# A change to a kernel

A Trainium2 kernel in raw Bass. Each change is traced through the code before it is run; then its result is given, and at the end why.

## The inputs

From the reference program:

~~~python
kernel_name = 'mk_flamingo_gated_d2_seqx_r8_4fc3f5'
~~~

The reference program's inputs, by name, type and shape:

~~~text
x: float32 [16, 128, 128]
ctx_1024: float32 [16, 120, 128]
g_xattn: float32 [2]
g_ffn: float32 [2]
L0_xattn_Wq: float32 [128, 128]
L0_xattn_bq: float32 [128]
L0_xattn_Wk: float32 [128, 128]
L0_xattn_bk: float32 [128]
L0_xattn_Wv: float32 [128, 128]
L0_xattn_bv: float32 [128]
L0_xattn_Wo: float32 [128, 128]
L0_xattn_bo: float32 [128]
L0_ffn_norm_scale: float32 [128]
L0_ffn_wg: float32 [128, 16]
L0_ffn_bg: float32 [16]
L0_ffn_w1: float32 [16, 128, 256]
L0_ffn_b1: float32 [16, 256]
L0_ffn_w2: float32 [16, 128, 128]
L0_ffn_b2: float32 [16, 128]
L1_xattn_Wq: float32 [128, 128]
L1_xattn_bq: float32 [128]
L1_xattn_Wk: float32 [128, 128]
L1_xattn_bk: float32 [128]
L1_xattn_Wv: float32 [128, 128]
L1_xattn_bv: float32 [128]
L1_ffn_W_exp: float32 [128, 512]
L1_ffn_b_exp: float32 [512]
L1_ffn_up_weights: float32 [9, 256, 2, 2]
L1_ffn_up_bias: float32 [512]
L1_ffn_down_weights: float32 [9, 256, 2, 2]
L1_ffn_W_con: float32 [512, 128]
L1_ffn_b_con: float32 [128]
L1_ffn_down_bias: float32 [128]
~~~

## The kernel

This version passes the check below. Parts that the changes do not touch are left out, as marked.

~~~python
from contextlib import ExitStack
import numpy as np
import concourse.bass as bass
from concourse import mybir
F32 = mybir.dt.float32
F32R = mybir.dt.float32r
ALU = mybir.AluOpType
ACT = mybir.ActivationFunctionType
AX = mybir.AxisListType
P = 128
GB = 4
LIMIT = 7.0
# ... lines 13 to 15 left out
class Own:
    def __init__(self, eng, sem):
        self.eng, self.sem, self.n, self.base = eng, sem, 0, 0
    def then_wait(self, ins):
        ins.then_inc(self.sem, 1)
        self.n += 1
        self.eng.wait_ge(self.sem, self.base + self.n)
    def mark(self, ins):
        ins.then_inc(self.sem, 1)
        self.n += 1
    def wait(self):
        self.eng.wait_ge(self.sem, self.base + self.n)
def flamingo_layers(nc, a, out):
    NT, NB, D = a["x"].shape
    M = a["ctx_1024"].shape[2]
    E = a["L0_ffn_wg"].shape[1]
    HD = 8
    H = D // HD
    HG = 4
    HR = H // HG
    G = NB // GB
    GT = GB * NT
    HID = a["L1_ffn_W_exp"].shape[1]
# ... lines 39 to 44 stand in the diff
        def sb(name, shape, dt=F32):
            return ctx.enter_context(nc.sbuf_tensor(name, shape, dt))
        def sem(name):
            return ctx.enter_context(nc.semaphore(name))
        x_sb = sb("x_sb", [P, NB, D])
        xr = sb("xr", [P, NB, D])
        v_all = sb("v_all", [M, NB, 2 * D])
        v1_all = v_all[:, :, D:2 * D]
        k1_all = sb("k1_all", [P, NB * M])
        ks = sb("ks", [P, 2, HR, GB * M])
        w1_hi = sb("w1_hi", [P, E, 2, P], F32R)
        w1_lo = sb("w1_lo", [P, E, 2, P], F32R)
        w2_sb = x_sb
# ... lines 58 to 61 left out
        warm = sb("warm", [P, 2])
        rings = sb("rings", [P, 7, 2, GT])
        ident = sb("ident", [P, P])
        which = sb("which", [P, 32])
        NG = 4
        gates = sb("gates", [P, NG, GT])
# ... lines 68 to 70 left out
        rows = sb("rows", [P, 5 * D + 4 + E])
        bcast = rows[:, 0:5 * D].rearrange("p (i d) -> p i d", i=5)
        graw, bg_bc = rows[:, 5 * D:5 * D + 4], rows[:, 5 * D + 4:5 * D + 4 + E]
        BV0, BV1, BO, BC, BD = range(5)
        cols = sb("cols", [P, 5 + 5 * HC + 2 * E])
        CQ1, CK1, CNS, CQ0, CK0 = range(5)
        bcol, up_bias = cols[:, 0:5], cols[:, 5:5 + HC]
        ubw2 = cols[:, 5 + HC:5 + 5 * HC].rearrange("p (k j c) -> p k j c", k=2, j=2)
# ... lines 79 to 85 stand in the diff
        xnt = sb("xnt", [P, GT])
# ... lines 87 to 99 stand in the diff
        on = sb("on", [P, H, HD])
        ont = sb("ont", [P, P])
        lg = sb("lg", [P, GB, E])
        top = sb("top", [P, GB, 8])
        gw = sb("gw", [P, 6, GB, E])
        gs = sb("gs", [P, 4, GB])
        gf = sb("gf", [P, GB, E])
        gt = sb("gt", [E, 2, GT])
# ... lines 108 to 128 left out
        bfly = sb("bfly", [P, 2, HID])
        bft = sb("bft", [P, HID])
        bfx = sb("bfx", [P, HID])
        ubs = sb("ubs", [HC, 3, P])
        ubx = sb("ubx", [P, 3, HC])
        ubw = sb("ubw", [HC, (STAGES - 2) * 2 * P])
        wup = sb("wup", [P, HID])
        wdn = sb("wdn", [P, HC, D])
        upb = sb("upb", [P, HC])
        gh = x_sb[:, :, :].rearrange("p (c b) d -> p c (b d)", c=HC)
        bcd = sb("bcd", [P, D])
        bank = [ctx.enter_context(nc.psum_tensor(f"bank{i}", [P, 512], F32)) for i in range(8)]
        SB, PK, PQ, TP, PO = bank[0:4], bank[4], bank[5], bank[6], bank[7]
        OF = (2, 3, 0, 1)
        def score_bank(b, n):
# ... lines 144 to 153 stand in the diff
            ln2_var ln2_pow d_xn d_turned d_xnt d_h d_g d_o d_x4 d_out dve_own pool_own bw_ld0 bw_ld1
            bf_rdy wd_turned wd_rdy us_rdy ub_turned ub_rdy upb_rdy""".split()
        s = {n: sem(n) for n in names}
        HA, HB_, Y = (SB[1], SB[2], PQ), (SB[3], PK, PO), SB[0]
        def need(eng, name, value):
            if not isinstance(value, int) or value > 0:
                eng.wait_ge(s[name], value)
# ... lines 161 to 163 left out
        def first(g):
            return isinstance(g, int) and g == 0
# ... lines 166 to 173 left out
        def _(sp):
            sp.dma_start(wt[:, 0:4, :], a["weights"][:, 0:4, :]).then_inc(s["ld_wa"], 16)
# ... lines 176 to 178 left out
            sp.dma_start(wt[:, 4:NW, :], a["weights"][:, 4:NW, :]).then_inc(s["ld_wb"], 16)
            v = a["rows"]
            sp.dma_start(rows[:, :], bass.AP(tensor=v.tensor, offset=v.offset, ap=[[0, P], [1, v.shape[0]]])
                         ).then_inc(s["ld_small"], 16)
            sp.dma_start(ubs[:, 0, :], a["L1_ffn_b_exp"]).then_inc(s["ld_ub"], 16)
            sp.dma_start(ubw[:, :], a["flies_chunks"]).then_inc(s["ld_ub"], 16)
            def stack_k(g):
                for i in range(HG):
                    sp.dma_start(ks[32 * i:32 * i + HD, g % 2, :, :],
                                 kt_row[32 * i:32 * i + 32, g % 2, :]
                                 ).then_inc(s[f"ks_ld{g % 2}"], 16)
            def stack_q(g):
                for i in range(HG):
                    sp.dma_start(qs[32 * i:32 * i + HD, g % 2, :, :],
                                 qt_row[32 * i:32 * i + 32, g % 2, :]
                                 ).then_inc(s[f"qs_ld{g % 2}"], 16)
            sp.wait_ge(s["ks_fill"], 1)
            sp.wait_ge(s["kt_rdy"], 1)
            stack_k(0)
# ... lines 198 to 218 stand in the diff
                    if e == 0:
                        sp.wait_ge(s["m_gt"], g + 1)
                    need(sp, "m_eq", n + 1 - NG)
                    sp.dma_start(gates[:, n % NG, :], gt[e:e + 1, g % 2, :].unsqueeze(1).to_broadcast([1, P, GT])
                                 ).then_inc(s[f"m_gate{n % NG}"], 16)
            for g in range(G):
                sp.wait_ge(s["d_x4"], g + 1)
                sp.dma_start(out[:, g * GB:(g + 1) * GB, :],
                             xr[:, g * GB:(g + 1) * GB, :]).then_inc(s["d_out"], 16)
            sp.wait_ge(s["d_out"], 16 * G)
        @block.gpsimd
        def _(pool):
            own = Own(pool, s["pool_own"])
            own.mark(pool.memset(minus_half[:, :], -0.5))
# ... lines 233 to 240 stand in the diff
            pool.memset(pairs[:, :, :, 1, 16 + HD:16 + HD + 1], 1.0).then_inc(s["consts"], 1)
            pool.wait_ge(s["consts"], 1)
            NQ = E // 4
            def fetch(n):
                if n < NQ:
                    src = a["L0_ffn_w1"][:, 4 * n:4 * n + 4, :, :]
                    dst = bw[:, n % 2, :].rearrange("p (e t c) -> p e t c", e=4, t=2)
                elif n < NQ + 2 * STAGES:
                    v = a["flies"]
                    src = bass.AP(tensor=v.tensor, offset=v.offset + (n - NQ) * 2 * HID, ap=[[0, P], [1, 2 * HID]])
                    dst = bw[:, n % 2, :]
                else:
                    return
                pool.dma_start(dst, src).then_inc(s[f"bw_ld{n % 2}"], 16)
            def fetched(n):
                pool.wait_ge(s[f"bw_ld{n % 2}"], 16 * (n // 2 + 1))
            def inverse_root(k, n, both):
                pool.wait_ge(s["ln2_var"], k)
                j = 2 if both else 1
                pool.tensor_tensor(cs[:, 1, 0:j, 0:n], cs[:, 0, 0:j, 0:n],
                                   minus_half[:, 0:1].unsqueeze(2).to_broadcast([P, j, n]), ALU.pow
                                   ).then_inc(s["ln2_pow"], 1)
# ... lines 263 to 270 left out
            def straight(dst, w, src):
                own.mark(pool.tensor_tensor(dst, w, src, ALU.mult))
            def crossed(dst, w, src, S, width):
                own.mark(pool.tensor_tensor(paired(dst, width, S), paired(w, width, S), swapped(src, width, S), ALU.mult))
            def summed(dst, a_, b_):
                own.wait()
                own.then_wait(pool.tensor_tensor(dst, a_, b_, ALU.add))
            inverse_root(1, NB, False)
            for g in range(G):
                pool.wait_ge(s[f"ld_x{g}"], 16)
            fetch(0)
            fetch(1)
            pool.wait_ge(s["ld_ub"], 16 * 2)
            for k in range(STAGES - 2):
                src, w = ubs[:, k % 2, :], ubw[:, 2 * k * P:2 * (k + 1) * P]
                straight(bft[0:HC, 0:P], w[:, 0:P], src)
                crossed(ubs[:, 2, :], w[:, P:2 * P], src, 2 ** k, P)
                summed(ubs[:, (k + 1) % 2, :], bft[0:HC, 0:P], ubs[:, 2, :])
            pool.tensor_copy(ubs[:, 2, 0:1], ubs[:, 1, 0:1]).then_inc(s["us_rdy"], 1)
            pool.wait_ge(s["xn_rdy"], G)
# ... lines 291 to 296 stand in the diff
                hi, lo = w1_hi[:, 4 * q:4 * q + 4, :, :], w1_lo[:, 4 * q:4 * q + 4, :, :]
                own.then_wait(pool.tensor_copy(hi, src))
                ins = pool.tensor_tensor(lo, src, hi.bitcast(F32), ALU.subtract)
                ins.then_inc(s["w1_split"], 1)
                pool.wait_ge(s["w1_split"], q + 1)
                fetch(q + 2)
            pool.wait_ge(s["ub_rdy"], 1)
            for k in range(2):
                src, w = ubx[:, k, :], ubw2[:, k, :, :]
                straight(bft[:, 0:HC], w[:, 0, :], src)
                crossed(ubx[:, 2, :], w[:, 1, :], src, 2 ** k, HC)
# ... lines 308 to 316 stand in the diff
                    src = wdn[:, :, :].rearrange("p c d -> p (c d)")
# ... lines 318 to 329 stand in the diff
            def product(g, e):
                n = g * E + e + 1
                pool.wait_ge(s["m_eq"], n)
                pool.wait_ge(s["m_ec"], n)
                need(pool, "m_y", n - len(es))
                pool.tensor_tensor(es[e % len(es)], eq[:, e % 2, :], ec[:, e % 2, :], ALU.mult).then_inc(s["m_s"], 1)
# ... lines 336 to 341 stand in the diff
                        inverse_root(g + 3, GB, False)
                    if e == XT_AT and not last(g):
                        remainders(g + 1)
            remainders(0)
            pipelined(pool, mixture)
            inverse_root(G + 3, 3 * GB, False)
            inverse_root(G + 4, GB, False)
            inverse_root(G + 5, GB, False)
        @block.scalar
        def _(act):
# ... lines 352 to 355 left out
            act.dma_start(cols[:, :], a["cols"]).then_inc(s["ld_kb"], 16)
            for g in range(1, G):
                context_in(g)
            act.wait_ge(s["id_rdy"], 1)
            act.activation(warm[:, 0:1], minus_half[:, :], ACT.Exp)
            def keys(g):
                act.wait_ge(s["k0_mm"], g + 1)
                if g >= 2:
                    act.wait_ge(s[f"ks_ld{g % 2}"], 16 * HG)
                act.activation(kt_row[:, g % 2, :], bank[4][:, 0:GB * M], ACT.Identity,
                               bias=bcol[:, CK0:CK0 + 1]).then_inc(s["kt_rdy"], 1)
            def keys1(g):
                act.wait_ge(s["k1_mm"], g + 1)
                act.activation(k1_all[:, g * GB * M:(g + 1) * GB * M], bank[5][:, 0:GB * M], ACT.Identity,
                               bias=bcol[:, CK1:CK1 + 1]).then_inc(s["k1_rdy"], 1)
            def rows_t(g):
# ... lines 372 to 374 left out
                act.activation(xnt[:, :], bank[3][:, :], ACT.Copy).then_inc(s["xnt_rdy"], 1)
            def queries(g):
                act.wait_ge(s["q_mm"], g + 1)
                if g >= 2:
                    act.wait_ge(s[f"qs_ld{g % 2}"], 16 * HG)
                act.activation(qt_row[:, g % 2, :], bank[0][:, :], ACT.Identity,
                               bias=bcol[:, CQ0:CQ0 + 1]).then_inc(s["qt_rdy"], 1)
            act.wait_ge(s["ld_kb"], 16)
# ... lines 383 to 393 left out
            act.wait_ge(s["ld_small"], 16)
            act.activation(tg[:, :], graw, ACT.Tanh).then_inc(s["tanh_rdy"], 1)
# ... lines 396 to 400 left out
            def spread_values(b):
                act.wait_ge(s["v_rdy"], b // 2 + 1)
                if b >= 2:
                    act.wait_ge(s["pv_mm"], b - 1)
                for i in range(2):
                    ins = act.activation(
                        vst[:, b % 2, :, :].rearrange("p (x i) c -> p x i c", i=2)[:, :, i, 16 * i:16 * i + HD],
                        v_all[:, b, 0:D].rearrange("p (x i d) -> p x i d", i=2, d=HD)[:, :, i, :], ACT.Copy)
                ins.then_inc(s["v_st"], 1)
            def exps(b, gg):
                n = b * HG + gg
                act.wait_ge(s["st_mm"], n + 1)
                act.activation(prob[b % 2][:, gg, :], turned_bank(b, gg)[0:M, :], ACT.Exp, scale=SCALE).then_inc(s["exp_rdy"], 1)
# ... lines 414 to 419 stand in the diff
            def normed_t(g):
                act.wait_ge(s["m_turned"], g + 1)
                need(act, "m_xl", g)
                act.activation(xnt[:, :], (SB[0] if first(g) else TP)[:, :], ACT.Copy, scale=bcol[:, CNS:CNS + 1]
                               ).then_inc(s["m_xnt"], 1)
            def high_t(g):
                act.wait_ge(s["m_xnt"], g + 1)
                act.activation(high(g), xnt[:, :], ACT.Copy).then_inc(s["m_xh"], 1)
            def router_exp(g):
                act.wait_ge(s["m_lgd"], g + 1)
                act.activation(gw[:, 1, :, :], gw[:, 0, :, :], ACT.Exp).then_inc(s["m_exp"], 1)
            def gates_t(g):
                act.wait_ge(s["m_g_turned"], g + 1)
                need(act, "m_eq", (g - 1) * E)
# ... lines 434 to 441 stand in the diff
                if 0 <= b - 1 < NB:
                    heads_out(b - 1)
                if b == NB - 1:
                    normed_t(0)
# ... lines 446 to 454 left out
            def attn1_xt(g):
                act.wait_ge(s["c_turned"], g + 1)
                act.activation(xct, TP[:, :], ACT.Copy).then_inc(s["c_xnt"], 1)
            def attn1_qt(g):
                act.wait_ge(s["c_q"], g + 1)
                act.activation(qt, TP[:, :], ACT.Identity, bias=bcol[:, CQ1:CQ1 + 1]).then_inc(s["c_qt"], 1)
            def attn1_exp(g):
                act.wait_ge(s["c_max"], g + 1)
                for u in range(GB):
                    act.activation(p1[:, u, :], TP[:, u * M:(u + 1) * M], ACT.Exp, bias=mx1[:, u:u + 1],
                                   accum_out=sm1[:, u:u + 1]).then_inc(s["c_exp"], 1)
            def attn1_pt(g):
                act.wait_ge(s["c_p_turned"], g + 1)
                act.activation(p1t, TP[0:M, :], ACT.Copy).then_inc(s["c_pt"], 1)
            def turned_down():
                act.wait_ge(s["wd_turned"], 1)
                act.activation(wdn[:, :, :], TP[:, :].rearrange("p (c d) -> p c d", c=HC), ACT.Copy).then_inc(s["wd_rdy"], 1)
            def mixed(g):
                act.wait_ge(s["m_y"], g * E + E)
                act.activation(ys, SB[0][:, :], ACT.Copy).then_inc(s["m_ys"], 1)
            def mixture(g):
                for e in range(E):
                    n = g * E + e + 1
# ... lines 478 to 488 stand in the diff
                        mixed(g - 1)
                    if e == XT_AT and not last(g):
                        normed_t(g + 1)
                        high_t(g + 1)
                    if e == CX_AT and first(g):
                        turned_down()
                    if e == CX_AT and not first(g):
                        attn1_xt(g - 1)
                    if e == CQ_AT and not first(g):
# ... lines 498 to 500 left out
                    if e == EXP_AT and not first(g):
                        attn1_exp(g - 1)
                    if e == CP_AT and not first(g):
# ... lines 504 to 509 left out
            def hidden_xt(g):
                act.wait_ge(s["d_turned"], g + 1)
                act.activation(xnt[:, :], PK[:, :], ACT.Copy).then_inc(s["d_xnt"], 1)
            def hidden(g):
                if g >= 1:
                    act.wait_ge(s["d_o"], g)
                for c in range(HC):
                    act.wait_ge(s["d_h"], g * HC + c + 1)
                    act.activation(gh[:, c, :], SB[c][:, :], ACT.Gelu, bias=upb[:, c:c + 1]).then_inc(s["d_g"], 1)
# ... lines 519 to 532 left out
        def _(pe):
            pe.wait_ge(s["id_rdy"], 1)
            def keys(g):
                pe.wait_ge(s[f"ctx_ld{g}"], 16)
                if g >= 1:
                    pe.wait_ge(s["kt_rdy"], g)
                pe.matmul(bank[4][:, 0:GB * M], wt[:, WK0, :], ctx_t[:, g, :], start=True, stop=True).then_inc(s["k0_mm"], 1)
                if g >= 1:
                    pe.wait_ge(s["k1_rdy"], g)
                pe.matmul(bank[5][:, 0:GB * M], wt[:, WK1, :], ctx_t[:, g, :], start=True, stop=True).then_inc(s["k1_mm"], 1)
            def both_values(g):
                for half in range(2):
                    if g >= 1:
                        pe.wait_ge(s["v_rdy"], 2 * g - 1 + half)
                    for u in (2 * half, 2 * half + 1):
                        mm = pe.matmul(bank[6 + half][0:M, (u % 2) * 2 * D:(u % 2 + 1) * 2 * D],
                                       ctx_t[:, g, u * M:(u + 1) * M],
                                       wt[:, WV0:WV0 + 2, :].rearrange("p i c -> p (i c)"), start=True, stop=True)
                    mm.then_inc(s["v_mm"], 1)
            def turn_rows0(g):
# ... lines 553 to 555 left out
                for u in range(GB):
                    mm = pe.transpose(bank[3][:, u * P:(u + 1) * P], xn_all[:, g * GB + u, :], ident[:, :])
                mm.then_inc(s["xn_turned"], 1)
            def queries(g):
                pe.wait_ge(s["xnt_rdy"], g + 1)
                if g >= 1:
                    pe.wait_ge(s["qt_rdy"], g)
                pe.matmul(bank[0][:, :], wt[:, WQ0, :], xnt[:, :], start=True, stop=True).then_inc(s["q_mm"], 1)
            pe.wait_ge(s["ld_wa"], 16)
# ... lines 565 to 569 left out
            pe.wait_ge(s["ld_wb"], 16)
# ... lines 571 to 579 left out
            pe.matmul(bank[1][:, 0:HC], ubs[:, 1, :], ident[0:HC, 0:HC], start=True, stop=True).then_inc(s["ub_turned"], 1)
            queries(3)
            pe.wait_ge(s["qt_rdy"], G)
            pe.wait_ge(s["xnt_rdy"], G)
            pe.wait_ge(s["ub_rdy"], 1)
            def rows_of(b):
                return (b // GB) % 2, slice(b % GB * M, (b % GB + 1) * M), slice(b % GB * P, (b % GB + 1) * P)
            def phase(b, half):
# ... lines 588 to 594 stand in the diff
                    if ahead % GB == 0 and half == 0:
                        pe.wait_ge(s[f"ks_ld{ia}"], 16 * HG * (ahead // (2 * GB) + 1))
                        pe.wait_ge(s[f"qs_ld{ia}"], 16 * HG * (ahead // (2 * GB) + 1))
                    need(pe, "nt_rdy", ahead * HG + 2 * half - 1)
                for r in range(HR):
# ... lines 600 to 620 stand in the diff
                need(pe, "on_rdy", b)
                for half in range(2):
                    for odd in range(2):
                        for j in range(4):
                            h = half * 8 + 2 * j + odd
                            mm = pe.matmul(PO[32 * j:32 * j + 32, half * P:(half + 1) * P], vst[:, b % 2, h, :],
                                           prob[b % 2][:, h % HG, (h // HG) * P:(h // HG + 1) * P],
                                           start=(odd == 0), stop=(odd == 1))
                mm.then_inc(s["pv_mm"], 1)
            def turn_heads(b):
                pe.wait_ge(s["ot_rdy"], b + 1)
                for half in range(2):
                    mm = pe.transpose(PO[:, half * P:(1 + half) * P], ot[:, half * P:(half + 1) * P], ident[:, :])
# ... lines 634 to 640 stand in the diff
                pe.wait_ge(s["ont_rdy"], b + 1)
                pe.matmul(TP[:, 0:P], ont[:, :], wt[:, WO0, :], start=True, stop=True).then_inc(s["o_mm"], 1)
            def turn_normed(g):
                pe.wait_ge(s["m_xn"], g + 1)
                need(pe, "m_x2", g - 1)
                if g == 1:
                    pe.wait_ge(s["x1_rdy"], NB)
                for u in range(GB):
                    mm = pe.transpose((SB[0] if first(g) else TP)[:, u * P:(u + 1) * P], xn[:, u, :], ident[:, :])
                mm.then_inc(s["m_turned"], 1)
            def logits(g):
                pe.wait_ge(s["m_xnt"], g + 1)
                for u in range(GB):
                    mm = pe.matmul((SB[0] if first(g) else TP)[:, u * E:(u + 1) * E], xnt[:, u * P:(u + 1) * P], wg_sb[:, :],
                                   start=True, stop=True)
                mm.then_inc(s["m_lg_mm"], 1)
            def turn_gates(g):
# ... lines 658 to 661 left out
                for u in range(GB):
                    mm = pe.transpose((SB[0] if first(g) else TP)[0:E, u * P:(u + 1) * P], gf[:, u, :], ident[:, :])
                mm.then_inc(s["m_g_turned"], 1)
# ... lines 665 to 672 left out
            pe.wait_ge(s["kt_rdy"], G)
            pe.wait_ge(s["k1_rdy"], G)
            for b in range(NB):
# ... lines 676 to 685 left out
                if b == NB - 1:
                    pe.wait_ge(s["ld_moe"], 16 * 2)
# ... lines 688 to 690 left out
                if b == NB - 2:
                    pe.wait_ge(s["nt_rdy"], HG * NB)
# ... lines 693 to 698 left out
            pe.wait_ge(s["ld_w2"], 16)
            pe.wait_ge(s["b1_rdy"], 1)
# ... lines 701 to 716 left out
            def turn_mixed(g):
                pe.wait_ge(s["m_ys"], g + 1)
                for u in range(GB):
                    mm = pe.transpose(TP[:, u * P:(u + 1) * P], ys[:, u * P:(u + 1) * P], ident[:, :])
                mm.then_inc(s["m_ys_turned"], 1)
            def turn_down():
                pe.wait_ge(s["bf_rdy"], 1)
                pe.wait_ge(s["m_lgd"], 2)
                for c in range(HC):
                    mm = pe.transpose(TP[:, c * P:(c + 1) * P], bfly[:, STAGES % 2, c * P:(c + 1) * P], ident[:, :])
                mm.then_inc(s["wd_turned"], 1)
            def attn1_turn(g):
# ... lines 729 to 731 left out
                for u in range(GB):
                    mm = pe.transpose(TP[:, u * P:(u + 1) * P], xc[:, u, :], ident[:, :])
                mm.then_inc(s["c_turned"], 1)
            def attn1_q(g):
                pe.wait_ge(s["c_xnt"], g + 1)
                pe.matmul(TP[:, :], wt[:, WQ1, :], xct, start=True, stop=True).then_inc(s["c_q"], 1)
            def attn1_scores(g):
                pe.wait_ge(s["c_qt"], g + 1)
                for u in range(GB):
                    mm = pe.matmul(TP[:, u * M:(u + 1) * M], qt[:, u * P:(u + 1) * P],
                                   k1_all[:, bass.ds((g * GB + u) * M, M)], start=True, stop=True)
                mm.then_inc(s["c_s"], 1)
            def attn1_p(g):
                pe.wait_ge(s["c_exp"], (g + 1) * GB)
                for u in range(GB):
                    mm = pe.transpose(TP[0:M, u * P:(u + 1) * P], p1[:, u, :], ident[:, :])
                mm.then_inc(s["c_p_turned"], 1)
            def attn1_values(g):
                pe.wait_ge(s["c_pt"], g + 1)
                for u in range(GB):
                    mm = pe.matmul(TP[:, u * P:(u + 1) * P], p1t[:, u * P:(u + 1) * P],
                                   v1_all[:, bass.ds(g * GB + u, 1), :], start=True, stop=True)
                mm.then_inc(s["c_pv"], 1)
# ... lines 755 to 794 left out
            pe.wait_ge(s["m_sg"], G * E)
            pe.wait_ge(s["m_eb"], G * E)
            def turn_rows(g):
# ... lines 798 to 800 left out
                for u in range(GB):
                    mm = pe.transpose(PK[:, u * P:(u + 1) * P], xn[:, u, :], ident[:, :])
                mm.then_inc(s["d_turned"], 1)
# ... lines 804 to 810 left out
            def hidden_out(g):
# ... lines 812 to 816 left out
                for u in range(GB):
                    for c in range(HC):
                        mm = pe.matmul(PO[:, u * P:(u + 1) * P], gh[:, c, u * P:(u + 1) * P], wdn[:, c, :],
                                       start=(c == 0), stop=(c == HC - 1))
                mm.then_inc(s["d_o"], 1)
# ... lines 822 to 835 left out
            hidden_in(3)
            hidden_out(2)
            hidden_out(3)
        @block.vector
        def _(dve):
# ... lines 841 to 847 stand in the diff
                own.mark(dve.tensor_tensor(cs[:, 2, 0, 0:n], stat[:, :, 1], stat[:, :, 4], ALU.subtract))
                own.mark(dve.tensor_tensor(cs[:, 3, 0, 0:n], stat[:, :, 2], stat[:, :, 5], ALU.add))
                own.wait()
                own.mark(dve.tensor_scalar(mean_, mean_, 0.5, None, ALU.mult))
                own.mark(dve.tensor_tensor(cs[:, 2, 0, 0:n], cs[:, 2, 0, 0:n], cs[:, 2, 0, 0:n], ALU.mult))
                own.mark(dve.tensor_scalar(cs[:, 3, 0, 0:n], cs[:, 3, 0, 0:n], 1.0 / D, EPS, ALU.mult, ALU.add))
                own.wait()
                ins = dve.scalar_tensor_tensor(cs[:, 0, 0, 0:n], cs[:, 2, 0, 0:n], 0.25, cs[:, 3, 0, 0:n],
                                               ALU.mult, ALU.add)
                if both:
                    own.then_wait(ins)
                    ins = dve.tensor_scalar(cs[:, 0, 1, 0:n], cs[:, 0, 0, 0:n], 1.0 + EPS, -EPS, ALU.mult, ALU.add)
                ins.then_inc(s["ln2_var"], 1)
            def refined(k, n, rstd_, j=1):
                dve.wait_ge(s["ln2_pow"], k)
                root, sq, v = cs[:, 1, 0:j, 0:n], cs[:, 4, 0:j, 0:n], cs[:, 0, 0:j, 0:n]
                own.then_wait(dve.tensor_tensor(sq, root, root, ALU.mult))
                own.then_wait(dve.tensor_tensor(sq, sq, v, ALU.mult))
                own.then_wait(dve.tensor_scalar(sq, sq, -0.5, 1.5, ALU.mult, ALU.add))
                own.then_wait(dve.tensor_tensor(rstd_, root, sq, ALU.mult))
# ... lines 868 to 873 left out
            def biased_values(g):
                for half in range(2):
                    b = g * GB + 2 * half
                    dve.wait_ge(s["v_mm"], 2 * g + half + 1)
                    dve.tensor_tensor(v_all[:, b:b + 2, :], bank[6 + half][0:M, :].rearrange("p (u d) -> p u d", u=2),
                                      bcast[0:M, BV0:BV0 + 2, :].rearrange("p i d -> p (i d)")
                                      .unsqueeze(1).to_broadcast([M, 2, 2 * D]), ALU.add).then_inc(s["v_rdy"], 1)
            for g in range(G):
                dve.wait_ge(s[f"ld_x{g}"], 16)
                for b in range(g * GB, (g + 1) * GB):
                    own.mark(dve.bn_stats(stats[:, b, :], x_sb[:, b, :]))
            own.wait()
            variances(NB, stats, mean[:, :])
            dve.wait_ge(s["ld_small"], 16)
            biased_values(0)
            refined(1, NB, rr[:, 0:1, :])
            normed_rows(0)
            normed_rows(1)
            biased_values(1)
            normed_rows(2)
# ... lines 894 to 920 stand in the diff
                own.then_wait(dve.reciprocal(rden[:, :], pv[:, :, HD]))
                dve.tensor_tensor(on[:, :, :], pv[:, :, 0:HD], rden[:, :].unsqueeze(2).to_broadcast([P, H, HD]),
                                  ALU.mult).then_inc(s["on_rdy"], 1)
            def residual(b):
                dve.wait_ge(s["o_mm"], b + 1)
                dve.wait_ge(s["xr_rdy"], b // GB + 1)
                dve.scalar_tensor_tensor(xr[:, b, :], TP[:, 0:P], tg[:, 0:1], xr[:, b, :],
                                         ALU.mult, ALU.add).then_inc(s["x1_rdy"], 1)
                dve.wait_ge(s["x1_rdy"], b + 1)
                own.mark(dve.bn_stats(stats[:, b, :], xr[:, b, :]))
            def norm_rows(g):
                for u in range(GB):
                    b = bass.ds(g * GB + u, 1)
                    ins = dve.tensor_scalar(xn[:, u, :], xr[:, b, :].rearrange("p o d -> p (o d)"),
                                            mean[:, b], rms[:, b], ALU.subtract, ALU.mult)
                ins.then_inc(s["m_xn"], 1)
            def router_top(g):
                dve.wait_ge(s["m_lg_mm"], g + 1)
                own.then_wait(dve.tensor_tensor(lg[:, :, :], (SB[0] if first(g) else TP)[:, 0:GB * E].rearrange("p (b e) -> p b e", b=GB),
# ... lines 940 to 943 left out
                own.wait()
                best = top[:, :, 0:1].to_broadcast([P, GB, E])
                dve.tensor_tensor(gw[:, 0, :, :], lg[:, :, :], best, ALU.subtract).then_inc(s["m_lgd"], 1)
            def router_ties(g):
# ... lines 948 to 950 left out
                own.wait()
                own.mark(dve.tensor_reduce(gs[:, 0, :], gw[:, 2, :, :], AX.X, ALU.add))
                src = 3
                for k, step in enumerate((1, 2, 4, 8)):
                    dst = 4 + k % 2
# ... lines 956 to 958 left out
                    own.wait()
                    src = dst
            def router_chosen(g):
                own.then_wait(dve.tensor_tensor(gw[:, 4, :, :], gw[:, 5, :, :],
                                                gs[:, 0, :].unsqueeze(2).to_broadcast([P, GB, E]), ALU.add))
                own.then_wait(dve.scalar_tensor_tensor(gw[:, 4, :, :], gw[:, 4, :, :], 4.5, gw[:, 3, :, :],
                                                       ALU.is_lt, ALU.mult))
                own.then_wait(dve.tensor_tensor(gw[:, 2, :, :], gw[:, 2, :, :], gw[:, 4, :, :], ALU.add))
                dve.wait_ge(s["m_exp"], g + 1)
                own.then_wait(dve.tensor_tensor(gw[:, 2, :, :], gw[:, 2, :, :], gw[:, 1, :, :], ALU.mult))
            def router_gates(g):
                own.then_wait(dve.tensor_reduce(gs[:, 1, :], gw[:, 2, :, :], AX.X, ALU.add))
                own.then_wait(dve.reciprocal(gs[:, 2, :], gs[:, 1, :]))
                need(dve, "m_g_turned", g)
                dve.tensor_tensor(gf[:, :, :], gw[:, 2, :, :], gs[:, 2, :].unsqueeze(2).to_broadcast([P, GB, E]),
                                  ALU.mult).then_inc(s["m_gf"], 1)
            dve.wait_ge(s["consts"], 1)
# ... lines 976 to 982 stand in the diff
                if b + 1 < NB:
# ... lines 984 to 991 stand in the diff
                if b == NB - 2:
                    refined(2, NB - GB, rr[:, :, 0:NB - GB], 2)
                    norm_rows(0)
                if b == NB:
# ... lines 996 to 998 left out
                if b >= 2:
                    residual(b - 2)
                if b == NB - GB + 1:
                    own.wait()
# ... lines 1003 to 1013 stand in the diff
            def rows_again(g):
                for u in range(GB):
                    b = bass.ds(g * GB + u, 1)
                    own.mark(dve.tensor_scalar(xo[:, u, :], xr[:, b, :].rearrange("p o d -> p (o d)"),
                                               mean[:, b], rstd[:, b], ALU.subtract, ALU.mult))
            def residual2(g):
                own.wait()
                dve.wait_ge(s["m_ys_turned"], g + 1)
                own.then_wait(dve.tensor_tensor(xo[:, :, :], xo[:, :, :],
                                                TP[:, :].rearrange("p (b d) -> p b d", b=GB), ALU.add))
                rows = xr[:, bass.ts(g, GB), :]
                dve.scalar_tensor_tensor(rows, xo[:, :, :], tg[:, 2:3], rows, ALU.mult, ALU.add
# ... lines 1026 to 1032 left out
            def attn1_variances(g):
# ... lines 1034 to 1038 left out
                own.wait()
# ... lines 1040 to 1051 left out
            def attn1_sums(g):
                dve.wait_ge(s["c_exp"], (g + 1) * GB)
                own.then_wait(dve.reciprocal(rs1[:, 0, :], sm1[:, :]))
                own.mark(dve.tensor_scalar(rs1[:, 1, :], rs1[:, 0, :], tg[:, 1:2], None, ALU.mult))
            def attn1_residual(g):
                own.wait()
                dve.wait_ge(s["c_pv"], g + 1)
                for u in range(GB):
                    row = xr[:, bass.ds(g * GB + u, 1), :].rearrange("p o d -> p (o d)")
                    ins = dve.scalar_tensor_tensor(row, TP[:, u * P:(u + 1) * P], rs1[:, 1, u:u + 1], row,
# ... lines 1062 to 1070 left out
            def mixture(g):
                for e in range(E):
                    j, n = e % 2, g * E + e + 1
                    dve.wait_ge(s["m_sg"], n)
                    dve.wait_ge(s[f"m_gate{(n - 1) % NG}"], 16 * ((n - 1) // NG + 1))
                    need(dve, "m_s", n - 2)
                    dve.scalar_tensor_tensor(eq[:, j, :], esg[:, j, :], GELU_LIMIT, gates[:, (n - 1) % NG, :],
                                             ALU.min, ALU.mult).then_inc(s["m_eq"], 1)
                    dve.wait_ge(s["m_eb"], n)
# ... lines 1080 to 1114 left out
            def normed(g):
                own.wait()
# ... lines 1117 to 1127 left out
            def residual4(g):
                rows = xr[:, g * GB:(g + 1) * GB, :]
                own.wait()
                dve.wait_ge(s["d_o"], g + 1)
                dve.scalar_tensor_tensor(rows, PO[:, :].rearrange("p (b d) -> p b d", b=GB), tg[:, 3:4], rows,
                                         ALU.mult, ALU.add).then_inc(s["d_x4"], 1)
            done = 3 * GB
            rows_again(G - 1)
            own.wait()
# ... lines 1137 to 1151 left out
            own.wait()
# ... lines 1153 to 1213 left out
~~~

## The check

Each version is built for the chip and then run in the instruction-level simulator with its race detector on. The run must end, and the outputs must be finite and agree with the reference within bounds. A version can fail by a data race, a semaphore race, a deadlock, NaN or inf, wrong values, a read of memory that it has not written, or a refusal by the build. The simulator fills memory that was never written with NaN and refuses most reads of bytes that still belong to an earlier tile.

## Change 1, to the kernel above

~~~diff
--- before.py
+++ after.py
@@ -39,6 +39,7 @@
     STAGES = a["flies"].shape[0] // 2
     HC = HID // P
     LAG, XT_AT, LG_AT, CX_AT, CQ_AT, CS_AT, EXP_AT, CP_AT, CV_AT, GT_AT = 3, 6, 7, 8, 9, 10, 11, 12, 13, 15
+    LATE = 2
     SCALE = HD ** -0.5
     assert NT == P and D == P and H == HG * HR
     with ExitStack() as ctx:
@@ -79,7 +80,7 @@
         b1_in = cols[:, 5 + 5 * HC:5 + 5 * HC + 2 * E].rearrange("p (j e) -> p j e", j=2)
         tg = sb("tg", [P, 4])
         wg_sb = sb("wg_sb", [P, E])
-        b1c = sb("b1c", [P, 2, E])
+        b1c = sb("b1c", [P, E])
         b2_sb = sb("b2_sb", [E, D])
         xhl = sb("xhl", [P, 2, 2 * GT], F32R)
         xn = sb("xn", [P, GB, D])
@@ -87,13 +88,13 @@
         kt_row = sb("kt_row", [P, 2, GB * M])
         qt_row = sb("qt_row", [P, 2, GT])
         vst = sb("vst", [M, 2, H, 32])
-        nt = sb("nt", [P, HG, 32])
+        nt = sb("nt", [P, HG, HR])
+        mxr = sb("mxr", [HG * HR, 2, P])
         ot = sb("ot", [P, 2 * P])
         wide = sb("wide", [P, HG, HR * P])
         ring_row = rings[:, :, :, :].rearrange("p a b c -> p (a b c)")
         qs = ring_row[:, 0:8 * GT].rearrange("p (i r t) -> p i r t", i=2, r=HR)
         prob = (ring_row[0:M, 8 * GT:12 * GT].rearrange("p (g t) -> p g t", g=HG), wide[0:M, :, :])
-        qm = ring_row[:, 12 * GT:14 * GT].rearrange("p (i r t) -> p i r t", i=2, r=HR)
         xn_all = ring_row[:, 8 * GT:12 * GT].rearrange("p (b d) -> p b d", b=NB)
         ctx_t = wide[:, :, 0:GB * M]
         rden = sb("rden", [P, H])
@@ -144,10 +145,10 @@
             return bank[(HG * b + n) % 3]
         def turned_bank(b, gg):
             return bank[3 + (HG * b + gg) % 3]
-        names = """ld_x0 ld_x1 ld_x2 ld_x3 ld_wa ld_wb ld_kb ld_small ld_w2 ld_moe ld_ffn ld_ub ctx_ld0 ctx_ld1 ctx_ld2 ctx_ld3 id_rdy consts qs_zero ks_fill
+        names = """ld_x0 ld_x1 ld_x2 ld_x3 ld_wa ld_wb ld_kb ld_small ld_w2 ld_moe ld_ffn ld_ub ctx_ld0 ctx_ld1 ctx_ld2 ctx_ld3 id_rdy consts ks_fill
             tanh_rdy xr_rdy xn_rdy xn_turned xnt_rdy
             k0_mm kt_rdy k1_mm k1_rdy v_mm v_rdy q_mm qt_rdy ks_ld0 ks_ld1 qs_ld0 qs_ld1
-            s_mm nt_rdy nt_turned ntq_rdy st_mm exp_rdy v_st pv_mm ot_rdy ot_turned on_rdy on_turned ont_rdy o_mm x1_rdy
+            s_mm nt_rdy nt_turned mxr_rdy mx_ld0 mx_ld1 bo_rdy st_mm exp_rdy v_st pv_mm ot_rdy ot_turned on_rdy on_turned ont_rdy o_mm x1_rdy
             w1_split b1_rdy
             m_xn m_turned m_xnt m_xh m_xl m_lg_mm m_lgd m_exp m_gf m_g_turned m_gt m_ha m_hb m_gate0 m_gate1 m_gate2 m_gate3 m_sg m_eb m_eq
             m_ec m_s m_y m_ys m_ys_turned m_x2 c_xn c_turned c_xnt c_q c_qt c_s c_max c_exp c_p_turned c_pt c_pv c_x3
@@ -198,21 +199,29 @@
             sp.dma_start(wdn[:, :, :].rearrange("p c d -> p (c d)"), a["L1_ffn_W_con"]).then_inc(s["ld_ffn"], 16)
             sp.wait_ge(s["kt_rdy"], 2)
             stack_k(1)
-            sp.wait_ge(s["qs_zero"], 1)
             for g in range(2):
                 sp.wait_ge(s["qt_rdy"], g + 1)
                 stack_q(g)
             sp.dma_start(bfly[:, 0, :], a["L1_ffn_W_exp"]).then_inc(s["ld_ffn"], 16)
             sp.dma_start(wg_sb[:, :], a["L0_ffn_wg"]).then_inc(s["ld_moe"], 16)
             sp.dma_start(b2_sb[:, :], a["L0_ffn_b2"]).then_inc(s["ld_moe"], 16)
-            for g in range(2, G):
-                sp.wait_ge(s["kt_rdy"], g + 1)
-                sp.wait_ge(s["qt_rdy"], g + 1)
-                sp.wait_ge(s["st_mm"], (g - 1) * GB * HG)
-                stack_k(g)
-                stack_q(g)
-            sp.wait_ge(s["xr_rdy"], G)
-            sp.dma_start(w2_sb[:, :, :], a["L0_ffn_w2"]).then_inc(s["ld_w2"], 16)
+            def stack_max(b):
+                sp.wait_ge(s["mxr_rdy"], b + 1)
+                sp.dma_start(qs[HD:P:32, (b // GB) % 2, :, b % GB * P:(b % GB + 1) * P], mxr[:, b % 2, :]
+                             ).then_inc(s[f"mx_ld{b % 2}"], 16)
+            for b in range(NB):
+                stack_max(b)
+                g = b // GB + 1
+                if b == 2:
+                    sp.wait_ge(s["xr_rdy"], G)
+                    sp.dma_start(w2_sb[:, :, :], a["L0_ffn_w2"]).then_inc(s["ld_w2"], 16)
+                if b % GB == 0 and 2 <= g < G:
+                    sp.wait_ge(s["kt_rdy"], g + 1)
+                    sp.wait_ge(s["st_mm"], (g - 1) * GB * HG)
+                    stack_k(g)
+                if b % GB == 1 and 2 <= g < G:
+                    sp.wait_ge(s["qt_rdy"], g + 1)
+                    stack_q(g)
             for g in range(G):
                 for e in range(E):
                     n = g * E + e
@@ -233,8 +242,6 @@
             own.then_wait(pool.memset(ident[:, :], 0.0))
             pool.affine_select(out=ident[:, :], in_=ident[:, :], compare_op=ALU.not_equal, fill=1.0,
                                base=0, pattern=[[-1, P]], channel_multiplier=1).then_inc(s["id_rdy"], 1)
-            pool.memset(qs[:, :, :, :], 0.0).then_inc(s["qs_zero"], 1)
-            own.mark(pool.memset(nt[:, :, :], 0.0))
             own.then_wait(pool.memset(vst[:, :, :, :], 0.0))
             pairs = vst[:, :, :, :].rearrange("p b (x i) c -> p b x i c", i=2)
             own.then_wait(pool.memset(pairs[:, :, :, 0, HD:HD + 1], 1.0))
@@ -291,6 +298,13 @@
             pool.wait_ge(s["tanh_rdy"], 1)
             own.then_wait(pool.tensor_tensor(bcd[:, :], bcast[:, BC, :], bcast[:, BD, :], ALU.add))
             own.then_wait(pool.tensor_scalar(bcd[:, :], bcd[:, :], tg[:, 3:4], None, ALU.mult))
+            pool.wait_ge(s["ld_kb"], 16)
+            pool.tensor_scalar(b1c[:, :], b1_in[:, 1, :], 1.0, None, ALU.add).then_inc(s["b1_rdy"], 1)
+            pool.wait_ge(s["bo_rdy"], 1)
+            for g in range(G):
+                rows_ = slice(g * GB, (g + 1) * GB)
+                pool.tensor_tensor(xr[:, rows_, :], x_sb[:, rows_, :],
+                                   bcast[:, BO, :].unsqueeze(1).to_broadcast([P, GB, D]), ALU.add).then_inc(s["xr_rdy"], 1)
             for q in range(NQ):
                 fetched(q)
                 src = bw[:, q % 2, :].rearrange("p (e t c) -> p e t c", e=4, t=2)
@@ -308,9 +322,8 @@
                 summed(ubx[:, (k + 1) % 2, :], bft[:, 0:HC], ubx[:, 2, :])
             pool.tensor_tensor(upb[:, :], ubx[:, 0, :], up_bias, ALU.add).then_inc(s["upb_rdy"], 1)
             pool.wait_ge(s["ld_ffn"], 16 * 2)
-            for k in range(2 * STAGES):
+            def stage(k, op):
                 n = NQ + k
-                fetched(n)
                 w, down = bw[:, n % 2, :], k >= STAGES
                 S = 2 ** (2 * STAGES - 1 - k if down else k)
                 if k == STAGES:
@@ -318,12 +331,19 @@
                 else:
                     src = bfly[:, (k - STAGES if down else k) % 2, :]
                 dst = wup[:, :] if k == STAGES - 1 else bfly[:, ((k - STAGES if down else k) + 1) % 2, :]
-                straight(bft[:, :], w[:, 0:HID], src)
-                crossed(bfx[:, :], w[:, HID:2 * HID], src, S, HID)
-                summed(dst, bft[:, :], bfx[:, :])
-                fetch(n + 2)
-            pool.tensor_copy(bft[0:1, 0:1], bfly[0:1, STAGES % 2, 0:1]).then_inc(s["bf_rdy"], 1)
-            inverse_root(2, NB - GB, True)
+                if op == 0:
+                    fetched(n)
+                    straight(bft[:, :], w[:, 0:HID], src)
+                if op == 1:
+                    crossed(bfx[:, :], w[:, HID:2 * HID], src, S, HID)
+                if op == 2:
+                    summed(dst, bft[:, :], bfx[:, :])
+                    fetch(n + 2)
+            for k in range(2 * STAGES - LATE):
+                for op in range(3):
+                    stage(k, op)
+                if k == 2 * STAGES - LATE - 3:
+                    inverse_root(2, NB - GB, True)
             def remainders(g):
                 pool.wait_ge(s["m_xh"], g + 1)
                 pool.tensor_tensor(low(g), xnt[:, :], high(g).bitcast(F32), ALU.subtract).then_inc(s["m_xl"], 1)
@@ -336,6 +356,10 @@
             def mixture(g):
                 for e in range(E):
                     product(g, e)
+                    if first(g) and e < 3 * LATE:
+                        stage(2 * STAGES - LATE + e // 3, e % 3)
+                    if first(g) and e == 3 * LATE:
+                        pool.tensor_copy(bft[0:1, 0:1], bfly[0:1, STAGES % 2, 0:1]).then_inc(s["bf_rdy"], 1)
                     if e == LAG - 1 and first(g):
                         inverse_root(3, GB, True)
                     if e == LAG + 2 and not first(g):
@@ -414,6 +438,10 @@
             def heads_out(b):
                 act.wait_ge(s["pv_mm"], b + 1)
                 act.activation(ot[:, :], PO[:, 0:2 * P], ACT.Copy).then_inc(s["ot_rdy"], 1)
+            def turned_max(b):
+                act.wait_ge(s["nt_turned"], b + 1)
+                need(act, f"mx_ld{b % 2}", 16 * (b // 2))
+                act.activation(mxr[:, b % 2, :], TP[0:HG * HR, 0:P], ACT.Copy).then_inc(s["mxr_rdy"], 1)
             def attn_t(b):
                 act.wait_ge(s["on_turned"], b + 1)
                 act.activation(ont[:, :], TP[:, 0:P], ACT.Copy).then_inc(s["ont_rdy"], 1)
@@ -434,8 +462,11 @@
                 need(act, "m_y", (g - 2) * E + 1)
                 act.activation(gt[:, g % 2, :], (SB[0] if first(g) else TP)[0:E, :], ACT.Copy).then_inc(s["m_gt"], 1)
             act.wait_ge(s["consts"], 1)
+            turned_max(0)
             spread_values(0)
             for b in range(NB + 2):
+                if b + 1 < NB:
+                    turned_max(b + 1)
                 if b < NB:
                     exps(b, 0)
                     exps(b, 1)
@@ -478,11 +509,11 @@
                     act.wait_ge(s["m_ha"], n)
                     need(act, "m_eq", n - 2)
                     act.activation(esg[:, e % 2, :], HA[n % 3][:, :], ACT.Gelu_apprx_sigmoid,
-                                   bias=b1c[:, 0, e:e + 1]).then_inc(s["m_sg"], 1)
+                                   bias=b1_in[:, 0, e:e + 1]).then_inc(s["m_sg"], 1)
                     act.wait_ge(s["m_hb"], n)
                     need(act, "m_ec", n - 2)
                     act.activation(eb[:, e % 2, :], HB_[n % 3][:, :], ACT.Identity,
-                                   bias=b1c[:, 1, e:e + 1]).then_inc(s["m_eb"], 1)
+                                   bias=b1c[:, e:e + 1]).then_inc(s["m_eb"], 1)
                     if e == 0 and first(g):
                         gates_t(0)
                     if e == LAG - 1 and not first(g):
@@ -588,7 +619,7 @@
                 ahead = b + 2
                 if 0 <= b < NB:
                     i, mc, tc = rows_of(b)
-                    pe.wait_ge(s["ntq_rdy"], b + 1)
+                    pe.wait_ge(s[f"mx_ld{b % 2}"], 16 * (b // 2 + 1))
                     need(pe, "exp_rdy", b * HG + 2 * half - 1)
                 if ahead < NB:
                     ia, ma, ta = rows_of(ahead)
@@ -600,21 +631,21 @@
                     for j in range(2):
                         if 0 <= b < NB:
                             gg = 2 * half + j
-                            mm = pe.matmul(turned_bank(b, gg)[0:M, r * P:(r + 1) * P], ks[32 * gg:32 * gg + 32, i, r, mc],
-                                           qm[32 * gg:32 * gg + 32, b % 2, r, :], start=True, stop=True)
+                            mm = pe.matmul(turned_bank(b, gg)[0:M, r * P:(r + 1) * P], ks[32 * gg:32 * gg + HD + 1, i, r, mc],
+                                           qs[32 * gg:32 * gg + HD + 1, i, r, tc], start=True, stop=True)
                             if r == HR - 1:
                                 mm.then_inc(s["st_mm"], 1)
                         if ahead < NB:
                             n = 2 * half + j
-                            rows32 = slice(32 * OF[n], 32 * OF[n] + 32)
-                            mm = pe.matmul(score_bank(ahead, n)[:, r * M:(r + 1) * M], qs[rows32, ia, r, ta],
-                                           ks[rows32, ia, r, ma], start=True, stop=True)
+                            eight = slice(32 * OF[n], 32 * OF[n] + HD)
+                            mm = pe.matmul(score_bank(ahead, n)[:, r * M:(r + 1) * M], qs[eight, ia, r, ta],
+                                           ks[eight, ia, r, ma], start=True, stop=True)
                             if r == HR - 1:
                                 mm.then_inc(s["s_mm"], 1)
             def turn_max(b):
                 pe.wait_ge(s["nt_rdy"], (b + 1) * HG)
                 need(pe, "x1_rdy", b - 3)
-                pe.transpose(TP[:, 0:P], nt[:, :, :].rearrange("p g c -> p (g c)"), ident[:, :]).then_inc(s["nt_turned"], 1)
+                pe.transpose(TP[0:HG * HR, 0:P], nt[:, :, :].rearrange("p g c -> p (g c)"), ident[:, :]).then_inc(s["nt_turned"], 1)
             def values(b):
                 pe.wait_ge(s["exp_rdy"], (b + 1) * HG)
                 pe.wait_ge(s["v_st"], b + 1)
@@ -634,7 +665,7 @@
                 mm.then_inc(s["ot_turned"], 1)
             def turn_attn(b):
                 pe.wait_ge(s["on_rdy"], b + 1)
-                pe.wait_ge(s["ntq_rdy"], min(b + 4, NB))
+                pe.wait_ge(s["mxr_rdy"], min(b + 4, NB))
                 need(pe, "x1_rdy", b)
                 pe.transpose(TP[:, 0:P], on[:, :, :].rearrange("p h d -> p (h d)"), ident[:, :]).then_inc(s["on_turned"], 1)
             def project(b):
@@ -841,7 +872,7 @@
             own = Own(dve, s["dve_own"])
             dve.wait_ge(s["id_rdy"], 1)
             own.then_wait(dve.tensor_reduce(which[:, :], ident[:, :].rearrange("p (g c) -> p c g", c=32), AX.X, ALU.add))
-            own.then_wait(dve.tensor_copy(ks[:, 0, :, :], which[:, HD:HD + HR].unsqueeze(2).to_broadcast([P, HR, GB * M])))
+            own.then_wait(dve.tensor_copy(ks[:, 0, :, :], which[:, HD:HD + 1].unsqueeze(2).to_broadcast([P, HR, GB * M])))
             dve.tensor_copy(ks[:, 1, :, :], ks[:, 0, :, :]).then_inc(s["ks_fill"], 1)
             def variances(n, stat, mean_, both=False):
                 own.mark(dve.tensor_tensor(mean_, stat[:, :, 1], stat[:, :, 4], ALU.add))
@@ -894,27 +925,13 @@
             normed_rows(3)
             biased_values(2)
             dve.wait_ge(s["tanh_rdy"], 1)
-            own.then_wait(dve.tensor_scalar(bcast[:, BO, :], bcast[:, BO, :], tg[:, 0:1], None, ALU.mult))
+            dve.tensor_scalar(bcast[:, BO, :], bcast[:, BO, :], tg[:, 0:1], None, ALU.mult).then_inc(s["bo_rdy"], 1)
             dve.wait_ge(s["ub_turned"], 1)
             dve.tensor_copy(ubx[:, 0, :], bank[1][:, 0:HC]).then_inc(s["ub_rdy"], 1)
-            def biased_rows(g):
-                rows_ = slice(g * GB, (g + 1) * GB)
-                dve.tensor_tensor(xr[:, rows_, :], x_sb[:, rows_, :],
-                                  bcast[:, BO, :].unsqueeze(1).to_broadcast([P, GB, D]), ALU.add).then_inc(s["xr_rdy"], 1)
-            def expert_biases():
-                own.mark(dve.tensor_copy(b1c[:, 0, :], b1_in[:, 0, :]))
-                own.mark(dve.tensor_scalar(b1c[:, 1, :], b1_in[:, 1, :], 1.0, None, ALU.add))
-                own.wait()
-                dve.tensor_copy(warm[:, 1:2], b1c[:, 0, 0:1]).then_inc(s["b1_rdy"], 1)
             def maxima(b, n):
                 dve.wait_ge(s["s_mm"], b * HG + n + 1)
-                dve.tensor_reduce(nt[:, OF[n], HD:HD + HR], score_bank(b, n)[:, 0:HR * M].rearrange("p (r m) -> p r m", r=HR),
+                dve.tensor_reduce(nt[:, OF[n], :], score_bank(b, n)[:, 0:HR * M].rearrange("p (r m) -> p r m", r=HR),
                                   AX.X, ALU.max, negate=True).then_inc(s["nt_rdy"], 1)
-            def less_maxima(b):
-                dve.wait_ge(s["nt_turned"], b + 1)
-                dve.tensor_tensor(qm[:, b % 2, :, :], qs[:, (b // GB) % 2, :, b % GB * P:(b % GB + 1) * P],
-                                  TP[:, 0:P].unsqueeze(1).to_broadcast([P, HR, P]), ALU.add
-                                  ).then_inc(s["ntq_rdy"], 1)
             def weighted(b):
                 dve.wait_ge(s["ot_turned"], b + 1)
                 pv = PO[:, 0:2 * P].rearrange("p (h c) -> p h c", h=H)
@@ -976,7 +993,6 @@
             for n in range(HG):
                 maxima(0, n)
             biased_values(3)
-            less_maxima(0)
             for n in range(HG - 1):
                 maxima(1, n)
             for b in range(NB + 2):
@@ -984,8 +1000,6 @@
                     maxima(b + 1, HG - 1)
                 if b >= 2:
                     weighted(b - 2)
-                if b + 1 < NB:
-                    less_maxima(b + 1)
                 if b + 2 < NB:
                     for n in range(HG - 1):
                         maxima(b + 2, n)
@@ -1003,11 +1017,6 @@
                     variances(NB - GB, stats[:, 0:NB - GB, :], mean[:, 0:NB - GB], True)
                 if b == NB:
                     router_ties(0)
-                if b == 0:
-                    dve.wait_ge(s["ld_kb"], 16)
-                    expert_biases()
-                if b < NB and b % GB == 0:
-                    biased_rows(b // GB)
             router_gates(0)
             own.wait()
             variances(GB, stats[:, NB - GB:NB, :], mean[:, NB - GB:NB], True)
~~~

### Trace

1. The diff, in order.
   - `LATE = 2`; `b1c` shrinks to [P, E].
   - `nt` becomes [P, 4, 4]; `mxr` [16, 2, P] is new; `qm` goes.
   - Semaphores: `qs_zero` and `ntq_rdy` go; `mxr_rdy`, `mx_ld0/1` and `bo_rdy` come.
   - SP: `stack_max(b)` copies `mxr` to `qs` partitions 8, 40, 72, 104; `stack_k`, `stack_q` and the w2 load move into that loop.
   - Pool: memsets of `qs` and `nt` go; it now writes `b1c` and `xr`; the last two butterfly stages move into `mixture`.
   - ACT: `turned_max` copies `TP[0:16, 0:P]`; the first GELU bias comes from `b1_in`.
   - PE: `phase` waits on `mx_ld`, contracts 9 rows for turned scores and 8 for scores; `turn_max` writes 16 partitions; `turn_attn` waits on `mxr_rdy`.
   - DVE: `ks` fill uses one column; `less_maxima`, `biased_rows` and `expert_biases` go.

2. Is the arithmetic of the folded maximum right? `which[:, 8]` is 1 where p % 32 == 8, so `ks` row 8 of each group holds 1 for every r. `nt[:, OF[n], :]` turns to partition 4·OF+r. The DMA destination runs (4 partitions, 4 r, 128 t), the same flat order as 16×128. Row 32·gg+8 of `qs` for r therefore gets the negated maximum of group gg, head r. The nine-row product is score minus maximum.

3. Are unwritten bytes read now that the memsets are gone? The matmuls read `qs` rows 32i..32i+7 (`stack_q`) and row 32i+8 (`stack_max(b)`, waited on by `mx_ld{b%2}` ≥ 16·(b//2+1)). `nt` is written in full by four `maxima` before `turn_max`. Closed.

4. Can two DMAs share an `mx_ld` count? `turned_max(b)` needs 16·(b//2) before writing `mxr[:, b%2]`: b=2 needs 16, b=15 needs 112. DMA b−2 has fully landed before DMA b can be issued. The full multiple of 16 means landed, as the Trainium skill's DMA page says. Closed.

5. SP loop: b=2 waits `xr_rdy` 4; b=4 gives g=2, waits `st_mm` 16, then `stack_k(2)`; b=5 `stack_q(2)`. `phase(6,0)` is the first user (ahead=8). At b=8 and 9, g=3. No cycle.

6. Pool: `xr` reads `x_sb` after `ld_x` waits and `BO` after `bo_rdy`; `xn_rdy` G closes the DVE reads before w2 overwrites `x_sb`. `b1c` is ready before PE's `b1_rdy` wait, which precedes `m_ha`. For the late stages, if STAGES is 9, k=16 runs at e=0..2 and k=17 at e=3..5, with fetches issued at k=14 and 15. `own.wait` covers both partial products. `bf_rdy` comes at e=6, before the turn at 8. The definition of `bw` is left out, so its aliasing is not judged.

7. What waits went with `less_maxima(b)`? It was a DVE instruction after `dve.wait_ge(s["nt_turned"], b + 1)`. It gave two orders: DVE did not rewrite `nt` until PE had turned it, and any later `nt_rdy` implied that `TP` had been read. The `TP` read is now on ACT, a separate engine.

8. Where does `turn_max` stand on PE? The loop lines are left out but unchanged. In the old code `phase(b,1)` needed `nt_rdy` 4(b+2)+1, an increment after `less_maxima(b+1)`, which needed `turn_max(b+1)`. So `turn_max(b+1)` precedes `phase(b,1)`. Hence ACT's `turned_max(b+1)` before `exps(b,0)` makes no deadlock. Whether `turn_max(1)` comes before or after `phase(0,0)` is not printed, so both positions are followed.

9. Position one: `phase(0,0)` first, then `turn_max(1)`. `phase(0,0)` issues scores of b=2, n=0 and 1, with `s_mm` reaching 9 and 10. DVE at b=0 runs `maxima(1,3)`, which raises `nt_rdy` to 8, and skips `weighted`. Then `maxima(2,0)` waits only `s_mm` ≥ 9 and writes `nt[:, 2, :]`. `turn_max(1)` waits `nt_rdy` ≥ 8 and reads all of `nt`. After `nt_rdy` 8, nothing makes the write wait for the read. Does TensorE order help? The skill's TensorE page says matmuls complete in program order, but the `s_mm` increment belongs to an earlier matmul than the transpose, so it does not cover it. The DVE lines here are printed completely. An unordered read and write of `nt`.

10. Position two: `turn_max(1)` before `phase(0,0)`. The `nt` rewrite is now covered, since `s_mm` 9 follows the transpose. `TP` is then the question. `turn_max(0)` writes `TP[0:16, 0:P]`; ACT's `turned_max(0)` reads it after `nt_turned` ≥ 1. `turn_max(1)` waits `nt_rdy` ≥ 8 and `need(pe, "x1_rdy", -2)`, which emits nothing. `nt_rdy` 8 comes from DVE alone, by `maxima(0,*)`, `biased_values(3)` and `maxima(1,*)`, none waiting on `mxr_rdy`. The PE wait on `mx_ld0` is inside `phase(0,0)`, so later. PE's `kt_rdy` and `k1_rdy` waits are met by ACT instructions before `turned_max(0)`. PE may overwrite bank 6 while ACT reads it; the skill's PSUM page names such same-bank access a collision.

11. Could the unseen lines close either? They are unchanged and cannot name `mxr_rdy` or `mx_ld`, which are new. Only an old ACT semaphore raised after `turned_max(0)`, such as `v_st` or `exp_rdy`, could help in position two, and the old code had no need of it there. In position one the printed DVE lines leave no room.

12. Later trips: `turn_max(2)` finds `TP` covered, because `phase(0,1)` waits `exp_rdy` ≥ 1 and ACT runs `turned_max(1)` before `exps(0,0)`. The first trip remains open, so steady state does not rescue the kernel.

13. Forecast: the arithmetic, the counts and the moved Pool work hold. Removing `less_maxima` drops a wait serving both `nt` and `TP`; its replacement covers only one at the first block under either PE order. The race detector is expected to report unordered accesses, on `nt` between PE and DVE or on `TP` between ACT and PE.

Verdict before the run: it fails with a data race (chance of passing: 12 in 100).

### Result

The version failed with a data race.

~~~text
RaceCondition: Single-core race (core 0)
WRITE(nt) without proper synchronization with prior op READ(nt) which is PE instruction #70, but this WRITE is only synchronized with PE instructions through #68.
Prior Instruction I-1772 :  PE Matmult wait:S[nt_rdy]>=4 out=[dt.float32@bank6_set:[[512, 16], [1, 128]]] in=[dt.float32@ident_set:[[128, 128], [1, 128]], dt.float32@nt_set:[[16, 128], [1, 16]]] start_tensor_calc=True stop_tensor_calc=True is_transpose=True tile_size=(128, 32) tile_position=(0, 0)  update:S[nt_turned]++1
Current Instruction I-3915 : DVE TensorReduce wait:S[s_mm]>=5 out=[dt.float32@nt_set+8:[[16, 128], [1, 4]]] in=[dt.float32@bank1_set:[[512, 128], [120, 4], [1, 120]]] op=AluOpType.max axis=AxisListType.X negate=True  update:S[nt_rdy]++1
~~~

## Trying a fix

Step 9 found this fault; the message shows it one block earlier. PE #70 is `turn_max(0)` reading `nt`; DVE's `maxima(1, 0)` rewrites it after `s_mm` >= 5, which covers PE only through #68. The deleted `less_maxima` held the missing `nt_turned` wait, so `maxima` must take it.

~~~diff
--- before.py
+++ after.py
@@ -931,4 +931,5 @@
             def maxima(b, n):
                 dve.wait_ge(s["s_mm"], b * HG + n + 1)
+                need(dve, "nt_turned", b)
                 dve.tensor_reduce(nt[:, OF[n], :], score_bank(b, n)[:, 0:HR * M].rearrange("p (r m) -> p r m", r=HR),
                                   AX.X, ALU.max, negate=True).then_inc(s["nt_rdy"], 1)
~~~

`maxima(b, n)` now follows the transpose of block b-1, the order that `less_maxima` gave at the same DVE position, so no new cycle is expected. #68 before #70 suggests that `turn_max(b + 1)` follows `phase(b, 0)`, whose `mx_ld` wait implies that ACT has read `TP`. The remaining risk is a second fault, in aliases of `rings` on left-out lines or in the late butterfly stages, since the first run stopped early. Chance of passing: 78 in 100.

The patched version passed the check.

The pass confirms that the `nt_turned` wait in `maxima` closes the `nt` race and brings no deadlock; the version was not run on a chip. It cures the fault. With one `nt`, block b's first maximum again waits for the transpose of block b-1, so that overlap is given up. The wait repeats for n = 1 to 3, where n = 0 suffices. The PE order that this try took for `turn_max(b + 1)` is inferred from the numbers in the message, because those PE loop lines are left out.

## Why change 1 failed

The rule, from code and message: an increment covers only PE instructions up to the one that carries it. Before the change `less_maxima(0)` stood between `maxima(0, n)` and `maxima(1, 0)`, and its wait held DVE until the transpose was done. The change left only `biased_values(3)` there, which waits `v_mm`.

On a chip the engines run in parallel and unsynchronised access is a real hazard by the overview skill page, so maxima could be corrupted; not run.

The trace in hindsight. The forecast was right, and step 7 decided it. Step 9 followed a later pair, `maxima(2,0)` against `turn_max(1)`; the check stopped one block earlier, by the same mechanism. Steps 8 to 10 branched on left-out PE loop lines. The numbers #68 and #70 fit the two final score matmuls of a half phase followed by the transpose, so position one is likely. There `phase(0,0)` waits `mx_ld0` before `turn_max(1)`, which covers `TP`; the second fault of step 10 is then likely absent. The patched version adds no wait for `TP` and passed, which agrees.

To carry over. When a consumer that waited on a turned or copied result moves to another engine, list every buffer whose reuse its wait also protected on the old engine, and start with the prologue's first reuse, checking which instruction carries the increment that remains.
